# A change to a kernel

A Trainium2 kernel in raw Bass. Each change is traced through the code before it is run; then its result is given, and at the end why.

## The inputs

From the reference program:

~~~python
kernel_name = 'mk_adaln_d2_jaxref_r4_989a66'
~~~

The reference program's inputs, by name, type and shape:

~~~text
L0_attn_x: float32 [8, 1024, 256]
L0_attn_W_qkv: float32 [256, 768]
L0_attn_W_out: float32 [256, 256]
L0_ffn_w_gate: float32 [704, 256]
L0_ffn_w_up: float32 [704, 256]
L0_ffn_w_down: float32 [256, 704]
L0_c: float32 [8, 256]
L0_wmod: float32 [256, 1536]
L1_attn_W_in: float32 [1024, 256]
L1_attn_conv_w: float32 [512, 1, 4]
L1_attn_conv_b: float32 [512]
L1_attn_W_x: float32 [96, 512]
L1_attn_W_dt: float32 [512, 64]
L1_attn_b_dt: float32 [512]
L1_attn_log_A: float32 [512, 16]
L1_attn_D_param: float32 [512]
L1_attn_W_out: float32 [256, 512]
L1_attn_ln_w: float32 [256]
L1_attn_ln_b: float32 [256]
L1_ffn_base_W: float32 [256, 256]
L1_ffn_base_b: float32 [256]
L1_ffn_shared_A: float32 [16, 256]
L1_ffn_shared_B: float32 [256, 16]
L1_ffn_routed_A: float32 [6, 16, 256]
L1_ffn_routed_B: float32 [6, 256, 16]
L1_ffn_router_W: float32 [6, 256]
L1_ffn_router_b: float32 [6]
L1_c: float32 [8, 256]
L1_wmod: float32 [256, 1536]
~~~

## The kernel

This version passes the check below. Parts that the changes do not touch are left out, as marked.

~~~python
import math
from contextlib import ExitStack
import numpy as np
import concourse.bass as bass
from concourse import mybir
F32 = mybir.dt.float32
BF16 = mybir.dt.bfloat16
I32 = mybir.dt.int32
ALU = mybir.AluOpType
ACT = mybir.ActivationFunctionType
AX = mybir.AxisListType
P = 128
T, D = 1024, 256
KD = D // P
QT = T // P
NH, HD = 16, 16
CH = 512
CT = CH // P
HG = 4
NG = NH // HG
# ... lines 21 to 23 left out
NROW = NPROD * HD
EDGE = 64
NEDGE = T // EDGE
KROWS = NROW + 2 * NPART + NEDGE
# ... lines 28 to 30 left out
SA, CA, GA, SB, CB, GB = range(6)
Q_PARTS = (0, 0, 1, 0, 2, 1)
K_PARTS = (0, 1, 0, 2, 0, 1)
class At:
# ... lines 35 to 38 left out
    def times(self, n, c=0):
        if isinstance(self.base, int):
            return n * (self.base * self.unroll + self.k) + c
        assert n * self.k + c >= 0
        return self.base * (n * self.unroll) + (n * self.k + c)
    def over(self, n, m=1, c=0):
        assert self.unroll % n == 0
        v = m * (self.k // n) + c
        if isinstance(self.base, int):
            return self.base * (m * self.unroll // n) + v
        assert v >= 0
        return self.base * (m * self.unroll // n) + v
def wait(eng, sem, value):
    if not isinstance(value, int) or value > 0:
        eng.wait_ge(sem, value)
# ... lines 54 to 64 left out
def setup(nc, A, S, K):
    sems = []
    with ExitStack() as local:
        def sb(name, shape, dt=F32):
            return local.enter_context(nc.sbuf_tensor(name, shape, dt))
        def sem(name):
            sems.append(nc.alloc_semaphore(name=name))
            return sems[-1]
        B = A["L0_c"].shape[0]
        psT = [local.enter_context(nc.psum_tensor(f"psT{i}", [P, 512], F32)) for i in range(4)]
# ... lines 75 to 125 left out
        def _(act):
# ... lines 127 to 129 left out
            for i, rows in enumerate((K["QS"], K["KS"])):
                rows = rows[NROW:KROWS, :, :, :].rearrange("p g h t -> p (g h) t")
# ... lines 132 to 195 left out
def project_qkv(nc, A, S, K):
    sems = []
    with ExitStack() as local:
        def sb(name, shape, dt=F32):
            return local.enter_context(nc.sbuf_tensor(name, shape, dt))
        def ps(name, shape, dt=F32):
            return local.enter_context(nc.psum_tensor(name, shape, dt))
        def sem(name):
            sems.append(nc.alloc_semaphore(name="a_" + name))
            return sems[-1]
        B = A["L0_attn_x"].shape[0]
        total = B * T // CH
        U = 2
# ... lines 209 to 216 left out
        xn = sb("a_xn", [P, 2, CT, D])
        hT = sb("a_hT", [P, 2, KD, CH])
        part = sb("a_part", [P, 2, NPART, 4, CH], BF16)
        rest = sb("a_rest", [P, 4, CH])
# ... lines 221 to 224 left out
        w_in, x_in = sem("w_in"), [sem("x_in0"), sem("x_in1")]
        st_done, mv_done, rs_step, rs_done = sem("st_done"), sem("mv_done"), sem("rs_step"), sem("rs_done")
# ... lines 227 to 230 left out
        stored, half_set, ones_set = [sem("stored0"), sem("stored1")], sem("half"), sem("ones")
# ... lines 232 to 237 left out
        def _(sp):
            sp.dma_start(wqkv[:, :, :], A["L0_attn_W_qkv"].rearrange("(k p) n -> p k n", p=P)).then_inc(w_in, 16)
            def load(at):
                sl = at.k % 2
                wait(sp, xn_done, at.times(1, -1))
                sp.dma_start(x[:, sl, :, :], xin[bass.ds(at.times(CH), CH), :].rearrange("(t p) d -> p t d", p=P)).then_inc(x_in[sl], 16)
            def step(f, g, c):
# ... lines 245 to 256 left out
                if c is not None:
                    sl = c.k % 2
                    tokens = bass.ds(c.times(CH), CH)
# ... lines 260 to 399 left out
def attend(nc, A, S, K):
    sems = []
    with ExitStack() as local:
        def sb(name, shape, dt=F32):
            return local.enter_context(nc.sbuf_tensor(name, shape, dt))
        def ps(name, shape, dt=F32):
            return local.enter_context(nc.psum_tensor(name, shape, dt))
        def sem(name):
            sems.append(nc.alloc_semaphore(name="b_" + name))
            return sems[-1]
        B = A["L0_attn_x"].shape[0]
        NQ = HG * QT
        total = B * NG
# ... lines 413 to 444 left out
        def units(eng, step):
            def at(n):
# ... lines 447 to 470 left out
        def _(sp):
            for half in range(2):
                sp.sem_inc(o_st[half], 16)
            def load(m):
                wait(sp, pv_done, m.times(QT, -QT * (NG - 1)))
                load_unit(sp, S, K, m.k % NG, m.over(NG))
# ... lines 477 to 487 left out
            def step(m, u):
# ... lines 489 to 493 left out
                turned = turned_before(u)
# ... lines 495 to 530 left out
        def _(pe):
# ... lines 532 to 580 left out
            def step(m, u):
                turned, joined = turned_before(u), joined_before(m, u)
# ... lines 583 to 604 left out
        def _(act):
# ... lines 606 to 613 left out
            def step(m, u):
                turned, joined = turned_before(u), joined_before(m, u)
# ... lines 616 to 631 left out
        def _(dve):
# ... lines 633 to 639 left out
            def normalise(u):
                g, o = u.k % NG, turned_rows()
                wait(dve, r_done, u.times(1, 1))
                if g % 2 == 0:
                    wait(dve, o_st[g // 2], u.over(NG, 16, 16))
                dve.tensor_tensor(O[:, :, g * HG * HD:(g + 1) * HG * HD].rearrange("p t (h c) -> p t h c", h=HG), o[:, :, :, 0:HD],
                                  rden[:, :, :].unsqueeze(3).to_broadcast([P, QT, HG, HD]), ALU.mult).then_inc(o_done, 1)
            def step(m, u):
                turned = turned_before(u)
# ... lines 649 to 672 left out
FF = 704
KF = -(-FF // P)
FR = FF - (KF - 1) * P
# ... lines 676 to 682 left out
def prepare(nc, A, S, K):
    sems = []
    with ExitStack() as local:
        def sb(name, shape, dt=F32):
            return local.enter_context(nc.sbuf_tensor("w_" + name, shape, dt))
        def sem(name):
            sems.append(nc.alloc_semaphore(name="w_" + name))
            return sems[-1]
        gate, up, down = sb("gate", [P, KF, D]), sb("up", [P, KF, D]), sb("down", [P, KD, FF])
# ... lines 692 to 697 left out
        psT = [local.enter_context(nc.psum_tensor(f"w_psT{i}", [P, 512], F32)) for i in range(8)]
        ffn_in, turn_in, pads, q_step, q_done, tr, ev, bias_in = (sem(n) for n in ("ffn_in", "turn_in", "pads", "q_step", "q_done", "tr", "ev", "bias_in"))
# ... lines 700 to 721 left out
        for n, w in enumerate((gate, up)):
            for r in range(KF):
                rows = P if r < KF - 1 else FR
# ... lines 725 to 755 left out
        def _(pe):
            pe.wait_ge(turn_in, 16 * (14 + KD * NQB))
            for j, (src, dst) in enumerate(turns):
# ... lines 759 to 762 left out
                rows, cols = src.shape
                pe.transpose(psT[j % 8][0:cols, 0:rows], src, K["ident"][0:rows, 0:rows]).then_inc(tr, 1)
        @block.scalar
        def _(act):
            for j, (src, dst) in enumerate(turns):
                rows, cols = src.shape
                act.wait_ge(tr, j + 1)
                turned = psT[j % 8][0:cols, 0:rows]
                if len(dst.shape) == 3:
                    turned = turned.rearrange("p (i q) -> p i q", q=QB)
# ... lines 773 to 804 left out
def feed_forward(nc, A, S, K):
    sems = []
    with ExitStack() as local:
        def sb(name, shape, dt=F32):
            return local.enter_context(nc.sbuf_tensor("c_" + name, shape, dt))
        def ps(name, shape):
            return local.enter_context(nc.psum_tensor("c_" + name, shape, F32))
        def sem(name):
            sems.append(nc.alloc_semaphore(name="c_" + name))
            return sems[-1]
        B = A["L0_attn_x"].shape[0]
        total, U, FIRST = B * QT, 2 * QT, 12
        LAGS = LAG_E, LAG_N, LAG_D, LAG_B, LAG_H, LAG_Q, LAG_C, LAG_O, LAG_S, LAG_V = 1, 2, 3, 5, 6, 7, 8, 9, 10, 11
        XS, OS = 16, 4
# ... lines 819 to 822 left out
        gated, xn, h = sb("gated", [P, 2, D]), sb("xn", [P, 2, D]), sb("h", [P, 2, D])
        st, mv, rstd, nmr, half = sb("st", [P, 2, 6]), sb("mv", [P, 2, 2]), sb("rstd", [P, 2, 1]), sb("nmr", [P, 2, 1]), sb("half", [P, 1])
        eps, minus, floor = sb("eps", [P, 1]), sb("minus", [P, 1]), sb("floor", [P, 1])
        NB_, HB_ = D // FB, FF // FB
# ... lines 827 to 829 left out
        ha, hs, hi, hv, he, hq = sb("ha", [P, 2, HB_]), sb("hs", [P, 2, HB_]), sb("hi", [P, 2, HB_]), sb("hv", [P, 2, FF]), sb("he", [P, 2, FF]), sb("hq", [P, 4, FF])
        hqT = sb("hqT", [P, 2, KF, P])
        out_g, unread, x2_sum = sb("outg", [P, 2, D]), sb("unread", [P, 2, D]), sb("x2_sum", [P, 2, 1])
        p_tr, p_wo, p_gu, p_hT, p_dn = ps("tr", [P, 2, KD, P]), ps("wop", [P, D]), ps("gu", [P, 3 * 512]), ps("hT", [P, 2, 512]), ps("dn", [P, D])
        w_in, m_in, gb_in, t_in = sem("w_in"), [sem("m_in0"), sem("m_in1")], [sem("gb_in0"), sem("gb_in1")], [sem(f"t_in{i}") for i in range(4)]
        o_tr, oT_done, wo_mm, gated_d, x1_done = sem("o_tr"), sem("oT"), sem("wo_mm"), sem("gated"), sem("x1")
        st_done, mv_done, rs_step, rs_done, xn_done, h_step, h_done, half_s = (sem(n) for n in ("st", "mv", "rs_step", "rs", "xn", "h_step", "h", "half"))
        xa_d, xs_d, xr_d, xi_d, xv_d, xe_d, xm_d, xt_d, xr2_d, xq_d = (sem(n) for n in ("xa", "xs", "xrec", "xi", "xv", "xe", "xm", "xt", "xround", "xq"))
        q_tr, xqT_d, gu_mm, sg_d, hh_d = sem("q_tr"), sem("xqT"), sem("gu_mm"), sem("sg"), sem("hh")
        ha_d, hs_d, hr_d, hi_d, hv_d, he_d, hm_d, ht_d, hr2_d, hq_d = (sem(n) for n in ("ha", "hs", "hrec", "hi", "hv", "he", "hm", "ht", "hround", "hq"))
        h_tr, hqT_d, dn_mm, og_d, x2_d = sem("h_tr"), sem("hqT"), sem("dn_mm"), sem("outg"), sem("x2")
        sum_d, neg_d, var_d = sem("x2_sum"), sem("x2_neg"), sem("x2_var")
        stored, passed = [sem(f"stored{i}") for i in range(XS)], sem("passed")
        block = local.enter_context(nc.Block())
        def row(at, v):
            return mrow[:, at.k // QT % 2, v - GA, :]
# ... lines 846 to 851 left out
        def _(sp):
            sp.dma_start(w_o[:, :, :], A["L0_attn_W_out"].rearrange("(k p) n -> p k n", p=P)).then_inc(w_in, 16)
            def load(n):
                if n.k % QT == 0:
                    wait(sp, h_done, n.times(1, -QT))
                    sp.dma_start(mrow[:, n.k // QT % 2, :, :].rearrange("p v d -> p (v d)"),
                                 S["mod"][bass.ds(n.over(QT), 1), 0, GA:GB, :].rearrange("b v d -> b (v d)").to_broadcast([P, 3 * D])).then_inc(m_in[n.k // QT % 2], 16)
                wait(sp, o_tr, n.times(1, 1 - OS))
                sp.dma_start(o[:, n.k % OS, :], S["o"][bass.ds(n.times(P), P), :]).then_inc(t_in[n.k % 4], 16)
                wait(sp, stored[n.k % XS], n.over(XS, 16))
                wait(sp, var_d, n.times(1, 1 - XS))
                sp.dma_start(x[:, n.k % XS, :], xin[bass.ds(n.times(P), P), :]).then_inc(t_in[n.k % 4], 16)
# ... lines 864 to 1087 left out
DN, NS, DR, TAPS = 512, 16, 64, 4
MD = DN // P
# ... lines 1090 to 1093 left out
QB = 32
NQB = P // QB
POOL_C = (0, 3, 6, 11)
DVE_C = tuple(n for n in range(NS) if n not in POOL_C)
SUMS = [[n for n in DVE_C if n + 2 == i] + [n for n in POOL_C if n + 3 == i] for i in range(NS + 2)]
SUM_ORDER = [n for sums in SUMS for n in sums]
HS, BG, BS = 4, 2, 3
def state_space(nc, A, S, K):
    sems = []
    with ExitStack() as local:
        def sb(name, shape, dt=F32):
            return local.enter_context(nc.sbuf_tensor("d_" + name, shape, dt))
        def ps(name, shape):
            return local.enter_context(nc.psum_tensor("d_" + name, shape, F32))
        def sem(name):
            sems.append(nc.alloc_semaphore(name="d_" + name))
            return sems[-1]
        B = A["L0_attn_x"].shape[0]
        total, U = B * T // CH, 2 * T // CH
# ... lines 1113 to 1129 stand in the diff
        conv_w, conv_b, b_dt, Dp = sb("conv_w", [P, MD, TAPS]), sb("conv_b", [P, MD, 1]), sb("b_dt", [P, MD, 1]), sb("Dp", [P, MD, 1])
        decay, eye, diag, cdiag = sb("decay", [P, MD, NS]), sb("eye", [P, QB]), sb("diag", [P, MD, QB]), sb("cdiag", [P, MD, TAPS, P])
        y, dA, pC, pf = ps("y", [P, NQB, CH]), ps("dA", [P, 2, CH]), ps("C", [P, CH]), ps("f", [P, CH])
        w_in, const, set_up, x_in, e_in, m_in = sem("w_in"), sem("const"), sem("set_up"), sem("x_in"), sem("e_in"), [sem("m_in0"), sem("m_in1")]
        g_in = [sem("g_in0"), sem("g_in1")]
# ... lines 1135 to 1147 stand in the diff
        def roles(at, is_front, s):
            f = at if s < total and is_front else None
            return f, *((at.back(lag) if s >= lag and (not isinstance(at.base, int) or s - lag < total) else None) for lag in (1, 2, 3))
        def product(c, n):
            return dBu[:, c.times(NS, n) % BS, :, :]
        def run(eng, *turns):
            def step(at, is_front, s):
                f, q, c, e = roles(at, is_front, s)
                for n in range(NS):
# ... lines 1157 to 1165 left out
        def _(sp):
# ... lines 1167 to 1174 left out
            def tokens(at):
                return bass.ds(at.times(CH), CH)
            def tiles(t):
                return t.rearrange("(t p) d -> p t d", p=P)
# ... lines 1179 to 1184 stand in the diff
                    sp.dma_start(mrow[:, f.k // 2 % 2, SA:CA + 1, :].rearrange("p v d -> p (v d)"),
                                 S["mod"][bass.ds(f.over(2), 1), 1, SA:CA + 1, :].rearrange("b v d -> b (v d)").to_broadcast([P, 2 * D])).then_inc(m_in[f.k // 2 % 2], 16)
                wait_before(sp, front_mm, f.times(NF, TR + KD - NF), passed)
                sp.dma_start(x[:, :, :], tiles(S["x2"][tokens(f), :])).then_inc(x_in, 16)
            def spread_next(c, g):
                if c is not None:
                    wait(sp, dBu_d, c.times(2 * NS, 2 * BG * (g - 1)))
                    spread_b(c, g)
            def step(at, is_front, s):
                f, q, c, e = roles(at, is_front, s)
                if f is not None:
                    load(f)
# ... lines 1197 to 1199 left out
                if f is not None:
                    wait(sp, h1_d, f.times(1, 1))
                    sp.dma_start(tiles(S["r"][tokens(f), :]), h1[:, :, :]).then_inc(h1_st, 16)
                spread_next(c, 5)
# ... lines 1204 to 1227 stand in the diff
        @block.tensor
# ... lines 1229 to 1241 stand in the diff
                    spread_c(c, n - 1)
                if n == 0 and e is not None:
                    spread_c(e, NS - 1)
                if n == 2 and c is not None:
                    wait(pe, silu_u, c.times(1, 1))
                    wait_before(pe, yz_d, c.times(1, 0), passed)
                    sum_blocks(lambda i, m: diag[i * QB:(i + 1) * QB, m, :], u, True, False).then_inc(y0_mm, 1)
            def sum_blocks(weights, values, start, stop):
                for i in range(NQB):
                    for m in range(MD):
                        last = pe.matmul(y[m * QB:(m + 1) * QB, i, :], weights(i, m), values[i * QB:(i + 1) * QB, m, :], start=start, stop=stop)
                return last
            def sum_state(c, n):
                if n in POOL_C:
                    wait_before(pe, hC_pool, c.times(len(POOL_C), POOL_C.index(n) + 1), passed)
                else:
                    wait_before(pe, hC_dve, c.times(len(DVE_C), DVE_C.index(n) + 1), passed)
                sum_blocks(lambda i, m: eye[i * QB:(i + 1) * QB, :], h[:, n % HS, :, :], False, n == SUM_ORDER[-1]).then_inc(y_mm, 1)
            def sums(c, e, n):
                if n + NS < len(SUMS) and e is not None:
                    for j in SUMS[n + NS]:
# ... lines 1263 to 1266 left out
            def output(e, j):
                if isinstance(e.base, int) and e.base * U + e.k + 2 >= total:
                    pe.wait_ge(act_read, NF * total)
                else:
# ... lines 1271 to 1277 stand in the diff
                    for i in range(NQB):
                        last = pe.matmul(p, dtu[:, e.k % 2, i, t * P:(t + 1) * P], K["w_outT"][:, i, :], start=False, stop=(i == NQB - 1))
                last.then_inc(out_mm, 1)
            def bank(q, i):
                wait(pe, act_read, q.times(NF, i))
                if i == WX:
                    wait(pe, ag_d, q.times(2, -3))
                if i == GT:
                    wait(pe, ag_d, q.times(2, -2))
# ... lines 1287 to 1326 left out
        def _(act):
# ... lines 1328 to 1330 left out
            def step_decay(c, n, m):
                if n == 0 and m == 0:
                    wait(act, dt_d, c.times(1, 1))
                wait(act, scanned, c.times(NS * MD, MD * n + m - 1))
                act.activation(dA[:, m % 2, :], dt[:, c.k % 2, m, :], ACT.Exp, scale=decay[:, m, n:n + 1]).then_inc(dA_d, 1)
# ... lines 1336 to 1357 stand in the diff
                        step_decay(c, n, m)
            def normalise(f, j, tiles):
                if 0 in tiles:
                    if j == 0:
                        wait(act, sx, 1 if f.base == 0 and f.k == 0 else 2)
                        wait(act, x_in, f.times(16, 16))
                    else:
                        wait(act, rs, f.times(1, 1))
                        wait(act, h_mul, f.times(1, 1))
                        wait(act, h1_d, f.times(1, 1))
                src = x if j == 0 else h1
                for t in tiles:
                    n = (f.base * U + f.k) * CT + t
                    bias, scale = (nmr_x[:, n:n + 1], rstd_x[:, n:n + 1]) if j == 0 else (nmr[:, t:t + 1], rstd[:, t:t + 1])
                    last = act.activation(x[:, t, :], src[:, t, :], ACT.Identity, bias=bias, scale=scale)
                if CT - 1 in tiles:
                    last.then_inc(xn1 if j == 0 else xn2, 1)
# ... lines 1375 to 1377 left out
            def turned(f, k):
                wait(act, front_mm, f.times(NF, 0))
                act.activation(xnT[:, k, :], bank(f, TR + k), ACT.Identity, bias=ln_b[:, k, :], scale=ln_w[:, k, :]).then_inc(act_read, 1)
            def carry(f):
# ... lines 1382 to 1404 left out
            def gate(q, m):
                p = bank(q, GT + m)
                if m == 0:
                    wait(act, yz_d, q.times(1, -1))
                act.activation(z[:, q.k % 2, m, :], p, ACT.Copy).then_inc(act_read, 1)
            def take_x(q):
                wait(act, lo_d, q.times(1, 0))
                wait(act, b_st, q.times(16, 0))
# ... lines 1413 to 1425 stand in the diff
                    wait(act, dA_d, q.times(NS * MD, -NS * MD))
                    wait(act, dtu_d, q.times(1, 0))
                act.activation(dt[:, q.k % 2, m, :], p, ACT.Relu, bias=b_dt[:, m, :], scale=-1.0).then_inc(act_read, 1)
            def grow(q):
                d = dt[:, q.k % 2, :, :]
                wait(act, act_read, q.times(NF, DT + MD))
# ... lines 1432 to 1436 left out
            def last_gate(c):
                if isinstance(c.base, int) and c.base * U + c.k == total - 1:
                    silu_gate(c)
            run(act, first_two,
# ... lines 1441 to 1464 stand in the diff
                if n == 0:
                    wait(pool, dtu_d, c.times(1, 1))
                if n % BG == 0:
                    g = n // BG
                    wait(pool, b_in[g % 2], c.times(8 * NS // BG, 16 * (g // 2) + 16))
                for j in range(2):
                    wait(pool, scanned, c.times(NS * MD, MD * (n - BS) + 2 * j + 2))
                    pool.tensor_tensor(product(c, n)[:, 2 * j:2 * j + 2, :], dtu[:, c.k % 2, 2 * j:2 * j + 2, :],
                                       Bn[:, n // BG % 2, n % BG, :].unsqueeze(1).to_broadcast([P, 2, CH]), ALU.mult).then_inc(dBu_d, 1)
                if n - 2 in POOL_C:
                    weigh(c, n - 2)
            pool.tensor_tensor(rstd_x[:, :], K["x2_var"][:, :], eps[:, :], ALU.add).then_inc(sx_step, 1)
# ... lines 1477 to 1482 left out
            scale_bias_x(slice(0, CT), 0)
            def scale_bias(f):
                wait(pool, stat, f.times(2, 2))
                wait(pool, xn2, f.times(1, 0))
                pool.tensor_tensor(rstd[:, :], mv[:, :, 1], eps[:, 0:CT], ALU.add).then_inc(rs_step, 1)
                pool.tensor_tensor(nmr[:, :], mv[:, :, 0], minus[:, :], ALU.mult).then_inc(rs_step, 1)
                wait(pool, rs_step, f.times(3, 2))
                pool.tensor_tensor(rstd[:, :], rstd[:, :], half[:, 0:CT], ALU.pow).then_inc(rs_step, 1)
                wait(pool, rs_step, f.times(3, 3))
                pool.tensor_tensor(nmr[:, :], nmr[:, :], rstd[:, :], ALU.mult).then_inc(rs, 1)
            def scale_bias_first(f):
# ... lines 1494 to 1502 stand in the diff
            def step_input(q):
                wait(pool, dt_d, q.times(1, 1))
# ... lines 1505 to 1516 stand in the diff
                dve.memset(t[:, :], value).then_inc(const, 1)
            for i in range(3):
# ... lines 1519 to 1523 left out
            dve.tensor_scalar(b_dt[:, :, :], b_dt[:, :, :], -1.0, V_MAX, ALU.mult, ALU.add).then_inc(const, 1)
            for m in range(MD):
# ... lines 1526 to 1531 left out
            def scan(c, e, n):
                if c is None:
                    return
                here = SUM_ORDER.index((n - HS) % NS) + 1
                wait(dve, y_mm, c.times(NS, here if n >= HS else here - NS))
                if c.k % 2:
                    wait(dve, last_put, c.over(2, NS, n + 1))
                for m in range(MD):
                    if m % 2 == 0:
                        wait(dve, dBu_d, c.times(2 * NS, 2 * n + m // 2 + 1))
                    wait(dve, dA_d, c.times(NS * MD, MD * n + m + 1))
# ... lines 1543 to 1549 stand in the diff
                dve.tensor_tensor(h[:, n % HS, :, :], h[:, n % HS, :, :], pC[:, :].unsqueeze(1).to_broadcast([P, MD, CH]), ALU.mult).then_inc(hC_dve, 1)
            def weigh_before(c, e, n):
                if n == 0 and e is not None:
                    weigh(e, NS - 1)
                if n - 1 in DVE_C and c is not None:
                    weigh(c, n - 1)
            def stats(f):
                wait(dve, h1_d, f.times(1, 1))
                wait(dve, stat, f.times(2))
                for t in range(CT):
                    last = dve.bn_stats(st[:, t, :], h1[:, t, :])
                last.then_inc(stat, 1)
                wait(dve, stat, f.times(2, 1))
                wait_before(dve, rs, f.times(1), passed)
# ... lines 1564 to 1589 stand in the diff
                wait(dve, dBu_d, e.times(2 * NS, 2 * NS))
                dve.tensor_tensor(dtu[:, e.k % 2, :, :], y[:, :, :], z[:, e.k % 2, :, :], ALU.mult).then_inc(yz_d, 1)
            def gate_out(e, j):
                wait(dve, g_in[e.k // 2 % 2], e.over(4, 16, 16))
                wait(dve, out_mm, e.times(2, j + 1))
# ... lines 1595 to 1602 stand in the diff
NHW = NA + 1
def experts(nc, A, S, K):
    sems = []
    with ExitStack() as local:
        def sb(name, shape, dt=F32):
            return local.enter_context(nc.sbuf_tensor("e_" + name, shape, dt))
        def ps(name, shape):
            return local.enter_context(nc.psum_tensor("e_" + name, shape, F32))
        def sem(name):
            sems.append(nc.alloc_semaphore(name="e_" + name))
# ... lines 1613 to 1621 stand in the diff
        rb = sb("rb", [P, NE])
        lg, mx, ex, sm, g = sb("lg", [P, CT, NE]), sb("mx", [P, CT]), sb("ex", [P, 2, CT, NE]), sb("sm", [P, CT]), sb("g", [P, CT, 2 * NE])
        top, pair, rep, wsum, w = sb("top", [P, CT, 8]), sb("pair", [P, CT, 8]), sb("rep", [P, CT, 2 * NE]), sb("wsum", [P, CT]), sb("w", [P, CT, NE])
# ... lines 1625 to 1631 stand in the diff
        NSOFT, NPICK = 3, 11
        LAG_G, LAG_D, LAG_C = 1, 2, 3
        def chunks(step):
            for s in range(total + LAG_C):
                step(*(s - lag if 0 <= s - lag < total else None for lag in (0, LAG_G, LAG_D, LAG_C)))
        def tiles(t, n):
            return t.unsqueeze(2).to_broadcast([P, CT, n])
        @block.sync
        def _(sp):
# ... lines 1641 to 1647 stand in the diff
            def step(f, g_, d, c):
# ... lines 1649 to 1656 stand in the diff
            chunks(step)
            for i in range(XS):
                sp.wait_ge(stored[i], 16 * total // XS)
# ... lines 1660 to 1692 left out
        def _(act):
            def step(f, g_, d, c):
# ... lines 1695 to 1697 left out
                if c is not None:
                    wait(act, hw_tr, c + 1)
                    wait(act, o_mm, c - 1)
                    act.activation(hwT[:, c % 2, :], p_hw[0:NHW, :], ACT.Copy).then_inc(hwT_d, 1)
                if f is not None:
                    sl = f % 2
                    wait(act, rs, f + 1)
                    wait(act, tr_d, f - 1)
                    for t in range(CT):
                        last = act.activation(xn[:, sl, t, :], x[:, f % XS, t, :], ACT.Identity, bias=nmr[:, sl, t:t + 1], scale=rstd[:, sl, t:t + 1])
                    last.then_inc(xn_d, 1)
            chunks(step)
# ... lines 1710 to 1715 stand in the diff
                    wait(pool, stat, 2 * f + 2)
                    wait(pool, xn_d, f - 1)
                    pool.tensor_tensor(rstd[:, sl, :], mv[:, sl, :, 1], eps[:, :], ALU.add).then_inc(rs_step, 1)
                    pool.tensor_tensor(nmr[:, sl, :], mv[:, sl, :, 0], minus[:, :], ALU.mult).then_inc(rs_step, 1)
                    wait(pool, rs_step, 3 * f + 2)
                    pool.tensor_tensor(rstd[:, sl, :], rstd[:, sl, :], half[:, :], ALU.pow).then_inc(rs_step, 1)
                    wait(pool, rs_step, 3 * f + 3)
                    pool.tensor_tensor(nmr[:, sl, :], nmr[:, sl, :], rstd[:, sl, :], ALU.mult).then_inc(rs, 1)
# ... lines 1724 to 1729 stand in the diff
            for t, value in ((half, -0.5), (eps, EPS), (minus, -1.0)):
                dve.memset(t[:, :], value).then_inc(const, 1)
# ... lines 1732 to 1738 left out
            def step(f, g_, d, c):
# ... lines 1740 to 1742 left out
                    done += 1
                    ins.then_inc(soft2, 1)
# ... lines 1745 to 1751 stand in the diff
                    wait(dve, a_mm, d + 1)
                    wait(dve, ex_d, d)
                    dve.tensor_tensor(lg[:, :, :], p_a[:, d % 2, :, NA:NA + NE], rb[:, :].unsqueeze(1).to_broadcast([P, CT, NE]), ALU.add).then_inc(soft, 1)
# ... lines 1755 to 1758 left out
                if f is not None:
                    for t in range(2, CT):
                        last = dve.bn_stats(st[:, f % 2, t, :], x[:, f % XS, t, :])
                    last.then_inc(stat, 1)
# ... lines 1763 to 1810 left out
                if c is not None:
                    wait(dve, g_in[c // 2 % GS], c // 2 // GS * 16 + 16)
                    wait(dve, o_mm, c + 1)
                    wait(dve, out_d, c - 1)
                    dve.tensor_tensor(og[:, c % 2, :, :], p_o[:, :, :], gate[:, c // 2 % GS, :].unsqueeze(1).to_broadcast([P, CT, D]), ALU.mult).then_inc(og_d, 1)
# ... lines 1816 to 1820 left out
          "L1_ffn_shared_B", "L1_ffn_routed_A", "L1_ffn_routed_B", "L1_ffn_router_W", "L1_ffn_router_b", "L1_c", "L1_wmod"]
def build(nc, A, out):
# ... lines 1823 to 1829 stand in the diff
            return {n: stack.enter_context(nc.sbuf_tensor(n, shape, dt)) for n, (shape, dt) in shapes.items()}
        K = kept(ctx, {"ident": ([P, P], F32), "ident_bf": ([P, P], BF16), "mask_qk": ([P, CH], F32), "mask_bf": ([P, P], BF16),
                       "sa0": ([P, KD, B], F32), "ca0": ([P, KD, B], F32), "sb1": ([P, KD, B], F32), "cb1": ([P, KD, B], F32)})
        with ExitStack() as rows:
            K.update(kept(rows, {"QS": ([P, NG, HG, T], BF16), "KS": ([P, NG, HG, T], BF16), "V": ([P, NG, QT, HG * VW], F32), "alp": ([P, NPART, P], BF16)}))
# ... lines 1835 to 1851 left out
def kernel(**inputs):
# ... lines 1853 to 1858 left out
    shape = given["L0_attn_x"].shape
    given["alibi"] = alibi_rows()
    arrays, A = {}, {}
    for name, a in given.items():
        arrays[f"in_{name}_dram"] = a
        A[name] = nc.dram_tensor(f"in_{name}_dram", a.shape, _mybir.dt.from_np(a.dtype), kind="ExternalInput").ap()
# ... lines 1865 to 1868 left out
~~~

## The check

Each version is built for the chip and then run in the instruction-level simulator with its race detector on. The run must end, and the outputs must be finite and agree with the reference within bounds. A version can fail by a data race, a semaphore race, a deadlock, NaN or inf, wrong values, a read of memory that it has not written, or a refusal by the build. The simulator fills memory that was never written with NaN and refuses most reads of bytes that still belong to an earlier tile.

## Change 1, to the kernel above

~~~diff
--- before.py
+++ after.py
@@ -1113,17 +1113,17 @@
         TR, IN, CV, WX, DT, GT = 0, KD, KD + MD, KD + 2 * MD, KD + 2 * MD + 1, KD + 3 * MD + 1
         NF = GT + MD
         mrow = sb("mrow", [P, 2, 3, D])
-        x, h1, xnT, x2e, h1e = sb("x", [P, CT, D]), sb("h1", [P, CT, D]), sb("xnT", [P, KD, CH]), sb("x2e", [P, CT, D]), sb("h1e", [P, CT, D])
+        x, h1, xnT, h1e = sb("x", [P, CT, D]), sb("h1", [P, CT, D]), sb("xnT", [P, KD, CH]), sb("h1e", [P, CT, D])
         st, mv, rstd, nmr, half = sb("st", [P, CT, 6]), sb("mv", [P, CT, 2]), sb("rstd", [P, CT]), sb("nmr", [P, CT]), sb("half", [P, B * QT])
         rstd_x, nmr_x = sb("rstd_x", [P, B * QT]), sb("nmr_x", [P, B * QT])
         eps, minus, sixteen, growth, v_max = sb("eps", [P, B * QT]), sb("minus", [P, CT]), sb("sixteen", [P, B * QT]), sb("growth", [P, 1]), sb("v_max", [P, 1])
         xi, u, z = sb("xi", [P, MD, TAPS - 1 + CH]), sb("u", [P, MD, CH]), sb("z", [P, 2, MD, CH])
         dt, dtu = sb("dt", [P, 2, MD, CH]), sb("dtu", [P, 2, MD, CH])
         xb, rest = sb("xb", [96, CH]), sb("rest", [96, CH])
-        mid = sb("mid", [96, CH], BF16)
+        mid, lo = sb("mid", [96, CH], BF16), sb("lo", [96, CH], BF16)
         bc = sb("bc", [96, 2, CH], BF16)
         pick = sb("pick", [96, 32], BF16)
-        Bn, Cn = sb("Bn", [P, 2, BG, CH]), sb("Cn", [P, 2, CH])
+        Bn, Cn = sb("Bn", [P, 2, BG, CH]), sb("Cn", [P, len(POOL_C), CH])
         dBu, h = sb("dBu", [P, BS, MD, CH]), sb("h", [P, HS, MD, CH])
         last_h = sb("last_h", [P, NS, MD, 1])
         ln_w, ln_b = sb("ln_w", [P, KD, 1]), sb("ln_b", [P, KD, 1])
@@ -1135,13 +1135,13 @@
         stat, rs_step, rs, xn1, h_mul, h1_d, xn2, h1_st, passed = (
             sem(n) for n in ("stat", "rs_step", "rs", "xn1", "h_mul", "h1", "xn2", "h1_st", "passed"))
         front_mm, act_read, carried, silu_u, silu_z = (sem(n) for n in ("front_mm", "act_read", "carried", "silu_u", "silu_z"))
-        hi_d, rest_d, mid_d, lo_d, mid_put = (sem(n) for n in ("hi", "rest", "mid", "lo", "mid_put"))
+        hi_d, rest_d, mid_d, lo_d, mid_put, lo_put = (sem(n) for n in ("hi", "rest", "mid", "lo", "mid_put", "lo_put"))
         exp_d, dt_d, dtu_d = (sem(n) for n in ("exp", "dt", "dtu"))
-        b_st, b_in = sem("b_st"), [sem("b_in0"), sem("b_in1")]
-        c_mm, c_ev, dA_d, dBu_d, scanned, last_put, hC_dve, hC_pool, y0_mm, y_mm = (
-            sem(n) for n in ("c_mm", "c_ev", "dA", "dBu", "scanned", "last_put", "hC_dve", "hC_pool", "y0_mm", "y_mm"))
+        b_st, b_in, cn_in = sem("b_st"), [sem("b_in0"), sem("b_in1")], [sem(f"cn_in{j}") for j in range(len(POOL_C))]
+        c_mm, dA_d, dBu_d, scanned, last_put, hC_dve, hC_pool, y0_mm, y_mm = (
+            sem(n) for n in ("c_mm", "dA", "dBu", "scanned", "last_put", "hC_dve", "hC_pool", "y0_mm", "y_mm"))
         sx_step, sx = sem("sx_step"), sem("sx")
-        yz_d, out_mm, ag_d, x3_d, stored = sem("yz"), sem("out_mm"), sem("ag"), sem("x3"), sem("stored")
+        yz_d, out_mm, ag_d, stored = sem("yz"), sem("out_mm"), sem("ag"), sem("stored")
         block = local.enter_context(nc.Block())
         def row(at, v, n=CT):
             return mrow[:, at.k // 2 % 2, v, :].unsqueeze(1).to_broadcast([P, n, D])
@@ -1179,6 +1179,9 @@
             def spread_b(at, g):
                 rows = S["bs"][g * BG:(g + 1) * BG, tokens(at)]
                 sp.dma_start(Bn[:, g % 2, :, :], rows.rearrange("(o n) t -> o n t", o=1).to_broadcast([P, BG, CH])).then_inc(b_in[g % 2], 16)
+            def spread_c(at, j):
+                row = NS + POOL_C[j]
+                sp.dma_start(Cn[:, j, :], S["bs"][row:row + 1, tokens(at)].to_broadcast([P, CH])).then_inc(cn_in[j], 16)
             def load(f):
                 if f.k % 2 == 0:
                     wait_before(sp, h1_d, f.times(1, -2), passed)
@@ -1204,24 +1207,31 @@
                 spread_next(c, 6)
                 if q is not None:
                     wait(sp, act_read, q.times(NF, WX + 1))
-                    sp.dma_start(S["bs"][:, tokens(q)], xb[DR:DR + NS, :]).then_inc(b_st, 16)
+                    sp.dma_start(S["bs"][:, tokens(q)], xb[DR:DR + 2 * NS, :]).then_inc(b_st, 16)
                 spread_next(c, 7)
                 if q is not None:
                     wait(sp, b_st, q.times(16, 16))
+                    for j in range(len(POOL_C) - 1):
+                        if c is not None:
+                            wait(sp, hC_pool, c.times(len(POOL_C), j + 1))
+                        spread_c(q, j)
                     for g in range(2):
                         if c is not None:
                             wait(sp, dBu_d, c.times(2 * NS, 2 * (NS - BG + BG * g)))
                         spread_b(q, g)
+                        if g == 0:
+                            if c is not None:
+                                wait(sp, hC_pool, c.times(len(POOL_C), len(POOL_C)))
+                            spread_c(q, len(POOL_C) - 1)
                 if e is not None:
-                    wait(sp, x3_d, e.times(1, 1))
-                    sp.dma_start(tiles(S["x3"][tokens(e), :]), x2e[:, :, :]).then_inc(stored, 16)
+                    wait(sp, ag_d, e.times(2, 2))
+                    sp.dma_start(tiles(S["a3"][tokens(e), :]), h1e[:, :, :]).then_inc(stored, 16)
                 if c is not None:
                     wait(sp, stored, c.times(16))
                     wait(sp, h1_st, c.times(16, 16))
                     sp.dma_start(h1e[:, :, :], tiles(S["r"][tokens(c), :])).then_inc(e_in, 16)
-                    sp.dma_start(x2e[:, :, :], tiles(S["x2"][tokens(c), :])).then_inc(e_in, 16)
                 if f is not None and f.k % 2 == 0:
-                    wait(sp, x3_d, f.times(1, -2))
+                    wait(sp, ag_d, f.times(2, -4))
                     sp.dma_start(mrow[:, f.k // 2 % 2, GA, :], S["mod"][bass.ds(f.over(2), 1), 1, GA, :].to_broadcast([P, D])).then_inc(g_in[f.k // 2 % 2], 16)
             pipeline(sp, step, total, U, U, 3)
             sp.wait_ge(stored, 16 * total)
@@ -1229,13 +1239,12 @@
         def _(pe):
             pe.wait_ge(set_up, 1)
             def spread_c(c, n):
-                if n == 0:
-                    wait(pe, lo_d, c.times(1, 1))
+                if n in POOL_C:
+                    return
+                if n == DVE_C[0]:
+                    wait(pe, lo_put, c.times(1, 1))
                     wait(pe, mid_put, c.times(1, 1))
-                if (n - 1) % NS in POOL_C:
-                    wait(pe, c_ev, c.times(len(POOL_C), POOL_C.index(n - 1) + 1))
-                else:
-                    wait(pe, hC_dve, c.times(len(DVE_C), sum(i < n for i in DVE_C)))
+                wait(pe, hC_dve, c.times(len(DVE_C), DVE_C.index(n)))
                 pe.matmul(pC[:, :], pick[:, NS + n:NS + n + 1].to_broadcast([96, P]), bc[:, c.k % 2, :], start=True, stop=True).then_inc(c_mm, 1)
             def spread(c, e, n):
                 if n > 0 and c is not None:
@@ -1271,7 +1280,7 @@
                     wait(pe, act_read, e.times(NF, 2 * NF + (GT if j else CV + MD)))
                 wait(pe, ag_d, e.times(2, j))
                 wait(pe, yz_d, e.times(1, 1))
-                wait(pe, e_in, e.times(32, 32))
+                wait(pe, e_in, e.times(16, 16))
                 for t in (2 * j, 2 * j + 1):
                     p = pf[:, t % 2 * D:t % 2 * D + D]
                     pe.matmul(p, K["ident"][:, :], h1e[:, t, :], start=True, stop=False)
@@ -1336,22 +1345,14 @@
             def keep_last(c, n):
                 wait(act, scanned, c.times(NS * MD, MD * n + MD))
                 act.activation(last_h[:, n, :, :], h[:, n % HS, :, CH - 1:CH], ACT.Copy).then_inc(last_put, 1)
-            def evacuate_c(c, n):
-                j = POOL_C.index(n)
-                wait(act, c_mm, c.times(NS, n + 1))
-                wait(act, hC_pool, c.times(len(POOL_C), j - 1))
-                act.activation(Cn[:, j % 2, :], pC[:, :], ACT.Copy).then_inc(c_ev, 1)
             def first_two(c, e, n):
                 if c is not None:
                     for m in (0, 1):
                         step_decay(c, n, m)
                 if n == 0 and e is not None and e.k % 2 == 0:
                     keep_last(e, NS - 1)
-                if n > 0 and c is not None:
-                    if c.k % 2 == 0:
-                        keep_last(c, n - 1)
-                    if n - 1 in POOL_C:
-                        evacuate_c(c, n - 1)
+                if n > 0 and c is not None and c.k % 2 == 0:
+                    keep_last(c, n - 1)
             def last_two(c, e, n):
                 if c is not None:
                     for m in (2, 3):
@@ -1413,13 +1414,16 @@
                 act.activation(xb[:, :], bank(q, WX)[0:96, :], ACT.Copy).then_inc(act_read, 1)
             def split_hi(q):
                 wait(act, act_read, q.times(NF, WX + 1))
-                wait(act, c_mm, q.times(NS, -NS))
+                wait(act, c_mm, q.times(len(DVE_C), -len(DVE_C)))
                 act.activation(bc[DR:96, q.k % 2, :], xb[DR:96, :], ACT.Copy).then_inc(hi_d, 1)
             def split_mid(q):
                 wait(act, rest_d, q.times(1, 1))
                 act.activation(mid[DR:96, :], rest[DR:96, :], ACT.Copy).then_inc(mid_d, 1)
                 wait(act, mid_d, q.times(1, 1))
                 act.activation(bc[32:DR, q.k % 2, :], mid[DR:96, :], ACT.Copy).then_inc(mid_put, 1)
+            def put_lo(q):
+                wait(act, lo_d, q.times(1, 1))
+                act.activation(bc[0:32, q.k % 2, :], lo[DR:96, :], ACT.Copy).then_inc(lo_put, 1)
             def below(q, m):
                 p = bank(q, DT + m)
                 if m == 0:
@@ -1441,24 +1445,24 @@
                 ({0: last_gate},
                  {0: lambda q: inner(q, 1), 1: lambda q: inner(q, 2), 2: lambda q: inner(q, 3), 8: take_x, 9: lambda q: below(q, 1), 10: lambda q: below(q, 3), 11: step_size,
                   13: lambda q: gate(q, 1), 14: lambda q: gate(q, 3)},
-                 {4: lambda f: normalise(f, 0, (2, 3)), 11: lambda f: normalise(f, 1, (1,)), 12: lambda f: normalise(f, 1, (3,)), 14: carry, 15: lambda f: turned(f, 1)}),
+                 {4: lambda f: normalise(f, 0, (2, 3)), 12: lambda f: normalise(f, 1, (1,)), 13: lambda f: normalise(f, 1, (3,)), 14: carry, 15: lambda f: turned(f, 1)}),
                 last_two,
                 ({},
                  {2: lambda q: convolved(q, 0), 3: lambda q: convolved(q, 1),
                   4: lambda q: convolved(q, 2), 5: lambda q: convolved(q, 3), 6: silu, 8: lambda q: (below(q, 0), split_hi(q)), 9: lambda q: below(q, 2),
-                  10: grow, 11: split_mid, 12: lambda q: gate(q, 0), 13: lambda q: gate(q, 2)},
-                 {3: lambda f: normalise(f, 0, (0, 1)), 10: lambda f: normalise(f, 1, (0,)), 11: lambda f: normalise(f, 1, (2,)),
+                  10: grow, 11: split_mid, 12: lambda q: gate(q, 0), 13: lambda q: gate(q, 2), 15: put_lo},
+                 {3: lambda f: normalise(f, 0, (0, 1)), 11: lambda f: normalise(f, 1, (0,)), 12: lambda f: normalise(f, 1, (2,)),
                   14: lambda f: turned(f, 0), 15: lambda f: inner(f, 0)}))
         @block.gpsimd
         def _(pool):
             pool.wait_ge(set_up, 1)
             def weigh(c, n):
                 j = POOL_C.index(n)
-                wait(pool, c_ev, c.times(len(POOL_C), j + 1))
+                wait(pool, cn_in[j], c.times(16, 16))
                 wait(pool, scanned, c.times(NS * MD, MD * n + MD))
                 if c.k % 2 == 0:
                     wait(pool, last_put, c.over(2, NS, n + 1))
-                pool.tensor_tensor(h[:, n % HS, :, :], h[:, n % HS, :, :], Cn[:, j % 2, :].unsqueeze(1).to_broadcast([P, MD, CH]), ALU.mult).then_inc(hC_pool, 1)
+                pool.tensor_tensor(h[:, n % HS, :, :], h[:, n % HS, :, :], Cn[:, j, :].unsqueeze(1).to_broadcast([P, MD, CH]), ALU.mult).then_inc(hC_pool, 1)
             def unit(c, e, n):
                 if c is None:
                     return
@@ -1494,9 +1498,11 @@
                 scale_bias(f)
                 if f.base == 0 and f.k == 0:
                     scale_bias_x(slice(CT, B * QT), 1)
-            def shift(f):
+            def modulate(f):
+                wait(pool, m_in[f.k // 2 % 2], f.over(4, 16, 16))
+                wait(pool, xn1, f.times(1, 1))
+                pool.tensor_tensor(x[:, :, :], x[:, :, :], row(f, CA), ALU.mult).then_inc(h_mul, 1)
                 wait(pool, h_mul, f.times(1, 1))
-                wait(pool, m_in[f.k // 2 % 2], f.over(4, 16, 16))
                 wait(pool, xn2, f.times(1, 0))
                 wait(pool, h1_st, f.times(16))
                 pool.tensor_tensor(h1[:, :, :], x[:, :, :], row(f, SA), ALU.add).then_inc(h1_d, 1)
@@ -1505,12 +1511,20 @@
                 wait(pool, silu_u, q.times(1, 1))
                 wait(pool, out_mm, q.times(2, -2))
                 pool.tensor_tensor(dtu[:, q.k % 2, :, :], dt[:, q.k % 2, :, :], u[:, :, :], ALU.mult).then_inc(dtu_d, 1)
-            def finish(e):
-                wait(pool, e_in, e.times(32, 32))
-                wait(pool, ag_d, e.times(2, 2))
-                pool.tensor_tensor(x2e[:, :, :], x2e[:, :, :], h1e[:, :, :], ALU.add).then_inc(x3_d, 1)
+            def split_rest(q):
+                rows = slice(DR, 96)
+                wait(pool, hi_d, q.times(1, 1))
+                wait(pool, mid_d, q.times(1, 0))
+                wait(pool, lo_d, q.times(1, 0))
+                pool.tensor_tensor(rest[rows, :], xb[rows, :], bc[rows, q.k % 2, :], ALU.subtract).then_inc(rest_d, 1)
+            def split_lo(q):
+                rows = slice(DR, 96)
+                wait(pool, mid_d, q.times(1, 1))
+                wait(pool, rest_d, q.times(1, 1))
+                wait(pool, lo_put, q.times(1, 0))
+                pool.tensor_tensor(lo[rows, :], rest[rows, :], mid[rows, :], ALU.subtract).then_inc(lo_d, 1)
             run(pool, unit,
-                ({15: finish}, {14: step_input}, {6: shift, 8: scale_bias_first}))
+                ({}, {10: split_rest, 14: lambda q: (step_input(q), split_lo(q))}, {6: modulate, 9: scale_bias_first}))
         @block.vector
         def _(dve):
             for t, value in ((half, -0.5), (eps, EPS), (minus, -1.0), (sixteen, 16.0), (growth, GROWTH), (v_max, V_MAX)):
@@ -1543,7 +1557,7 @@
                     start = 0.0 if c.k % 2 == 0 else last_h[:, n, m, :]
                     dve.tensor_tensor_scan(h[:, n % HS, m, :], dA[:, m % 2, :], product(c, n)[:, m, :], start, ALU.mult, ALU.add).then_inc(scanned, 1)
             def weigh(c, n):
-                wait(dve, c_mm, c.times(NS, n + 1))
+                wait(dve, c_mm, c.times(len(DVE_C), DVE_C.index(n) + 1))
                 wait(dve, scanned, c.times(NS * MD, MD * n + MD))
                 if c.k % 2 == 0:
                     wait(dve, last_put, c.over(2, NS, n + 1))
@@ -1564,26 +1578,11 @@
                 for t in range(CT):
                     last = dve.bn_aggr(mv[:, t, :], st[:, t, :])
                 last.then_inc(stat, 1)
-            def modulate(f):
-                wait(dve, m_in[f.k // 2 % 2], f.over(4, 16, 16))
-                wait(dve, xn1, f.times(1, 1))
-                dve.tensor_tensor(x[:, :, :], x[:, :, :], row(f, CA), ALU.mult).then_inc(h_mul, 1)
             def clear(f):
                 if f.k % 2:
                     return
                 wait(dve, front_mm, f.times(NF, CV + MD - NF))
                 dve.memset(xi[:, :, 0:TAPS - 1], 0.0).then_inc(carried, 1)
-            def split_rest(q):
-                rows = slice(DR, 96)
-                wait(dve, hi_d, q.times(1, 1))
-                wait(dve, mid_d, q.times(1, 0))
-                wait(dve, lo_d, q.times(1, 0))
-                dve.tensor_tensor(rest[rows, :], xb[rows, :], bc[rows, q.k % 2, :], ALU.subtract).then_inc(rest_d, 1)
-            def split_lo(q):
-                rows = slice(DR, 96)
-                wait(dve, mid_d, q.times(1, 1))
-                wait(dve, rest_d, q.times(1, 1))
-                dve.tensor_tensor(bc[0:32, q.k % 2, :], rest[rows, :], mid[rows, :], ALU.subtract).then_inc(lo_d, 1)
             def gate_y(e):
                 wait(dve, y_mm, e.times(NS, NS))
                 wait(dve, silu_z, e.times(1, 1))
@@ -1595,8 +1594,8 @@
                 dve.tensor_tensor(h1e[:, 2 * j:2 * j + 2, :], pf[:, :].rearrange("p (t d) -> p t d", d=D), row(e, GA, 2), ALU.mult).then_inc(ag_d, 1)
             run(dve, scan, weigh_before,
                 ({1: gate_y, 6: lambda e: gate_out(e, 0), 11: lambda e: gate_out(e, 1)},
-                 {9: split_rest, 12: split_lo},
-                 {4: modulate, 6: stats, 13: clear}))
+                 {},
+                 {7: stats, 13: clear}))
     release(nc, sems)
 NE, RK = 6, 16
 NA = RK + NE * RK
@@ -1613,9 +1612,10 @@
             return sems[-1]
         B = A["L0_attn_x"].shape[0]
         total = B * T // CH
-        XS, HS_, GS = 8, 4, 4
+        XS, HS_, GS, AS = 8, 4, 4, 4
         out = S["out"]
         gate = sb("gate", [P, GS, D])
+        a = sb("a", [P, AS, CT, D])
         x, xn, hT = sb("x", [P, XS, CT, D]), sb("xn", [P, 2, CT, D]), sb("hT", [P, HS_, KD, CH])
         st, mv, rstd, nmr, half = sb("st", [P, 2, CT, 6]), sb("mv", [P, 2, CT, 2]), sb("rstd", [P, 2, CT]), sb("nmr", [P, 2, CT]), sb("half", [P, CT])
         eps, minus = sb("eps", [P, CT]), sb("minus", [P, CT])
@@ -1625,7 +1625,7 @@
         hw, hwT, og = sb("hw", [P, 2, CT, NHW]), sb("hwT", [NHW, 2, CH]), sb("og", [P, 2, CT, D])
         p_tr, p_a, p_hw, p_o = ps("tr", [P, KD, CH]), ps("a", [P, 2, CT, P]), ps("hwp", [P, CH]), ps("o", [P, CT, D])
         rb_in, const, x_in, g_in = sem("rb_in"), sem("const"), [sem(f"x_in{i}") for i in range(XS)], [sem(f"g_in{i}") for i in range(GS)]
-        stat, rs_step, rs, xn_d, tr_d, hT_d, a_mm = (sem(n) for n in ("stat", "rs_step", "rs", "xn", "tr", "hT", "a_mm"))
+        x3_d, stat, rs_step, rs, xn_d, tr_d, hT_d, a_mm = (sem(n) for n in ("x3", "stat", "rs_step", "rs", "xn", "tr", "hT", "a_mm"))
         soft, ex_d, soft2, hw_d, hw_tr, hwT_d, o_mm, og_d, out_d = (sem(n) for n in ("soft", "ex", "soft2", "hw", "hw_tr", "hwT", "o_mm", "og", "out"))
         stored = [sem(f"stored{i}") for i in range(XS)]
         block = local.enter_context(nc.Block())
@@ -1641,7 +1641,9 @@
             sp.dma_start(rb[:, :], A["L1_ffn_router_b"].rearrange("(o e) -> o e", o=1).to_broadcast([P, NE])).then_inc(rb_in, 16)
             def load(n):
                 wait(sp, stored[n % XS], n // XS * 16)
-                sp.dma_start(x[:, n % XS, :, :], S["x3"][n * CH:(n + 1) * CH, :].rearrange("(t p) d -> p t d", p=P)).then_inc(x_in[n % XS], 16)
+                sp.dma_start(x[:, n % XS, :, :], S["x2"][n * CH:(n + 1) * CH, :].rearrange("(t p) d -> p t d", p=P)).then_inc(x_in[n % XS], 16)
+                wait(sp, x3_d, n - AS + 1)
+                sp.dma_start(a[:, n % AS, :, :], S["a3"][n * CH:(n + 1) * CH, :].rearrange("(t p) d -> p t d", p=P)).then_inc(x_in[n % XS], 16)
                 if n % 2 == 0:
                     wait(sp, og_d, n - 2 * (GS - 1))
                     sp.dma_start(gate[:, n // 2 % GS, :], S["mod"][n // 2:n // 2 + 1, 1, GB, :].to_broadcast([P, D])).then_inc(g_in[n // 2 % GS], 16)
@@ -1649,8 +1651,9 @@
                 if f == 0:
                     load(0)
                     load(1)
-                if f is not None and f + 2 < total:
-                    load(f + 2)
+                    load(2)
+                if f is not None and f + 3 < total:
+                    load(f + 3)
                 if c is not None:
                     wait(sp, out_d, c + 1)
                     sp.dma_start(out[c * CH:(c + 1) * CH, :].rearrange("(t p) d -> p t d", p=P), x[:, c % XS, :, :]).then_inc(stored[c % XS], 16)
@@ -1710,6 +1713,10 @@
         @block.gpsimd
         def _(pool):
             pool.wait_ge(const, 8)
+            def join(n):
+                wait(pool, x_in[n % XS], n // XS * 32 + 32)
+                pool.tensor_tensor(x[:, n % XS, :, :], x[:, n % XS, :, :], a[:, n % AS, :, :], ALU.add).then_inc(x3_d, 1)
+            join(0)
             def step(f, g_, d, c):
                 if f is not None:
                     sl = f % 2
@@ -1724,6 +1731,8 @@
                 if c is not None:
                     wait(pool, og_d, c + 1)
                     pool.tensor_tensor(x[:, c % XS, :, :], x[:, c % XS, :, :], og[:, c % 2, :, :], ALU.add).then_inc(out_d, 1)
+                if f is not None and f + 1 < total:
+                    join(f + 1)
             chunks(step)
         @block.vector
         def _(dve):
@@ -1745,7 +1754,7 @@
                 def pick_wait():
                     wait(dve, soft2, NPICK * d + done)
                 if f is not None:
-                    wait(dve, x_in[f % XS], f // XS * 16 + 16)
+                    wait(dve, x3_d, f + 1)
                     for t in range(2):
                         dve.bn_stats(st[:, f % 2, t, :], x[:, f % XS, t, :])
                 if d is not None:
@@ -1823,7 +1832,7 @@
     B = A["L0_attn_x"].shape[0]
     S = {"out": out.rearrange("b t d -> (b t) d")}
     for name, shape, dt in (("mod", [B, 2, 6, D], F32), ("parts", [NPART, 2 * D, B * T], BF16), ("v", [B * T, NH * VW], F32),
-                            ("o", [B * T, D], F32), ("x2", [B * T, D], F32), ("x3", [B * T, D], F32), ("r", [B * T, D], F32), ("bs", [NS, B * T], F32)):
+                            ("o", [B * T, D], F32), ("x2", [B * T, D], F32), ("a3", [B * T, D], F32), ("r", [B * T, D], F32), ("bs", [2 * NS, B * T], F32)):
         S[name] = nc.dram_tensor("scratch_" + name, shape, dt, kind="Internal").ap()
     with ExitStack() as ctx:
         def kept(stack, shapes):
~~~

### Trace

1. Hunks in order.
- state_space buffers: `x2e` removed, `lo` [96,CH] BF16 added, `Cn` goes from 2 slots to 4.
- Semaphores: `lo_put` and `cn_in[0..3]` added, `c_ev` and `x3_d` removed.
- sync: new `spread_c(at, j)` loads C rows from `S["bs"]`, whose store grows to 32 rows. `h1e` is stored to `a3`, `e_in` rises 16 per chunk, and the `GA` load waits on `ag_d`.
- tensor: `spread_c` skips POOL_C, and `c_mm` counts 12 per chunk.
- scalar: `evacuate_c` removed, `put_lo` added, second `normalise` one turn later.
- gpsimd: `weigh` reads `Cn[:, j]`. `modulate`, `split_rest`, `split_lo` arrive, `finish` leaves.
- vector: those three leave, `stats` moves to turn 7.
- experts: `a` with AS=4, `join`, `x3_d`, loads one chunk further ahead. Scratch: `a3`, and `bs` of 2*NS rows.

2. Do the C rows match? `pick[:, NS + n]` selects C at row 16+n of each 32-row block of `bc`. The store sends `xb[DR:DR + 2 * NS, :]`, partitions 64..95, to bs rows 0..31. `row = NS + POOL_C[j]` gives 16, 19, 22, 27, all below 32. The read follows `wait(sp, b_st, q.times(16, 16))`, so the DRAM write has landed. `take_x` still waits on `b_st` before overwriting `xb`. The rows match and are ordered.

3. `Cn` reuse. Chunk 0 is loaded at s=1 with c None. At s=2, q=1 and c=0: j=0 waits hC_pool 1, j=1 waits 2, j=2 waits 3, and j=3 waits 4. Pool's `weigh(0, n)` needs cn_in[j] ≥ 16, raised in the previous step. At chunk 5 the wait is 96 and the slot release is hC_pool ≥ 16+j+1. Each semaphore has one load in flight, as the next waits for the consumer of the last.

4. Can the sync queue block? The hC_pool 4 wait follows the dBu wait for 28. Pool produces dBu for n=13, then weighs n=11, in turn 13. Nothing there needs a load still behind it: groups up to 7 were issued by `spread_next(c, 7)`. The early store waits on h1_d before group 5. Pool's turn 6 needs only group 3, and its `xn1` comes from Act turn 4. No cycle.

5. Does pC lose protection with `c_ev` gone? DVE_C = 1,2,4,5,7,8,9,10,12,13,14,15. Only Vector now reads pC. `spread_c(c, 1)` waits hC_dve 12c, and n=4 waits 12c+2, the weighs of 1 and 2. The Vector wait is c_mm 12c+index+1. `split_hi` waits 12(q-1), all matmuls through chunk q-2, which used the same bc slot. The counts are consistent.

6. The split on GpSimd. `split_rest` reads and writes partitions 64..95 throughout, and `split_lo` keeps `lo[rows]` on the same partitions. No operand is in PSUM, which GpSimd cannot reach. The move to `bc[0:32]` is done by Act, as the mid part already does. rest reuse: `mid_d` q and `lo_d` q. lo reuse: `lo_put` q. mid reuse: `take_x` waits lo_d q before `split_mid(q)`. PE reads bc after lo_put and mid_put; mid_put follows rest_d, which follows hi_d.

7. Turn order of that chain: Act 8 (hi), Pool 10 (rest), Act 11 (mid), Pool 14 (lo), Act 15 (put), PE turn 2 of the next step. Pool turn 10 needs scans only through n=7. Act turn 11 therefore cannot be what Pool awaits. Pool's adjacent instructions that depend on each other carry waits: `rest_d`, `h_mul`, `rs_step`. That matters, since the Trainium skill's GPSIMD page says consecutive Pool instructions are not a barrier between cores.

8. `modulate` at Pool turn 6: xn1 is raised at Act turn 4. The multiply raises h_mul, which is awaited before the add. The add waits on xn2 and h1_st for the previous h1 readers. `stats` at Vector turn 7 waits on h1_d, and Pool turn 9 waits on stat.

Does `normalise` ending at Act turn 13 trap PE? PE's lines are partly left out. However, `bank` makes every front product wait for act_read of the one before on the single bank `pf`. The transposes for f therefore already follow gate(q,3), at Act turn 14. The delay adds no wait before that.

9. Output store. The sync engine waits ag_d e.times(2, 2), then stores h1e. The next h1e load waits stored 16·c, which covers e. PE waits e_in 16 per chunk, and one DMA now feeds it. The GA wait 2f-4 covers chunks through f-3, and the old pair in that slot is f-4 and f-3. A register-based negative value is asserted against in `times`. With a register base `f.times(1, -2)` needs k ≥ 2, and then 2k-4 ≥ 0.

10. Experts, loads. `x_in` gets 32 per visit; `join` waits n//8*32+32, so both full loads have landed. Load 4 waits x3_d 1, join(0) done, before taking a's slot 0. Load 8 waits stored[0] ≥ 16: chunk 0 is stored in step 3, and load 8 is issued in step 5. The gate wait og_d f-3 is met by Vector in step f-1, which needs no load from step f.

11. Experts, join order. Pool does join(0) first, then join(f+1) at the end of step f, so each of 0..total-1 is joined once. Vector step f needs join(f), at the end of Pool step f-1. That needs og_d of chunk f-4, which Vector gives in step f-1. Act reads x after rs, Pool adds in place after og_d, and the store follows out_d. Values: x2 plus gated a3 is the former x3.

12. Names: `sb("a", ...)` and `ps("a", ...)` both produce "e_a", one in SBUF and one in PSUM. Would the build object? The printed lines show no rule on repeated names, and the Trainium skill does not say. The neighbour `ps("hwp")` beside `sb("hw")` hints at avoidance. This stays a real uncertainty, not a shown fault.

13. Space. state_space gives back 4096 B for `x2e` and takes 4096 for Cn and 1024 for lo, net +1024 per partition. Its total cannot be formed, as weight lines are left out. Experts adds 16384 to a phase with far smaller buffers. PSUM is unchanged.

14. Weighing. No data fault, cycle or semaphore miscount was found. The riskiest new access is GpSimd's read of `Cn[:, j, :]`, closed by `wait(pool, cn_in[j], c.times(16, 16))` with the hC_pool waits in sync. The shared name "e_a" is the remaining doubt. The forecast is a pass.

Verdict before the run: it passes the check (chance of passing: 66 in 100).

### Result

The version was refused by the build.

~~~text
ValueError: Tensor name 'e_a' already used (TensorDebugInfo(tensor_name='e_a', format='NHCW', shape=VecI64([128, 4, 4, 256])))
  line 1875, in kernel: build(nc, A, out)
  line 1857, in build: experts(nc, A, S, K)
  line 1626, in experts: p_tr, p_a, p_hw, p_o = ps("tr", [P, KD, CH]), ps("a", [P, 2, CT, P]), ps("hwp", [P, CH]), ps("o", [P, CT, D])
  line 1609, in ps: return local.enter_context(nc.psum_tensor("e_" + name, shape, F32))
~~~

## Trying a fix

Step 12 left this open: `sb("a", [P, AS, CT, D])` takes "e_a" with shape 128, 4, 4, 256, and `ps("a", [P, 2, CT, P])` then asks for it again. One namespace serves both memories. Renaming the added buffer suffices; no other printed tensor name repeats.

~~~diff
--- before.py
+++ after.py
@@ -1616,5 +1616,5 @@
         out = S["out"]
         gate = sb("gate", [P, GS, D])
-        a = sb("a", [P, AS, CT, D])
+        a = sb("add_in", [P, AS, CT, D])
         x, xn, hT = sb("x", [P, XS, CT, D]), sb("xn", [P, 2, CT, D]), sb("hT", [P, HS_, KD, CH])
         st, mv, rstd, nmr, half = sb("st", [P, 2, CT, 6]), sb("mv", [P, 2, CT, 2]), sb("rstd", [P, 2, CT]), sb("nmr", [P, 2, CT]), sb("half", [P, CT])
~~~

The SBUF buffer becomes "e_add_in", which no printed tensor uses, so `ps("a", ...)` is the first to take "e_a". Size, slots and waits stay as they were. The refusal came before the simulator ran, so a race or stall in the longer chains of state_space could still show. The counts of `hC_pool`, `c_mm`, `cn_in` and `x3_d` agree on the printed lines, which favours a pass. Chance of passing: 77 in 100.

The patched version failed with a data race.

~~~text
RaceCondition: Serialization hazard (Pool instruction with Q7 core 4 reading SBUF partitions 64-79 then Pool instruction with Q7 core 0 reading SBUF partitions 64-79): the earlier instruction is Pool instruction #1705 and engine Pool is only synchronized with Pool instructions through #1704 when the current instruction issues; two Q7 cores both reading, or both writing, the same 16 SBUF partitions at the same time can corrupt data and hang the Pool engine (seen on trn2 hardware). Make the Pool engine wait for the earlier instruction's completion before it issues the current one.
Earlier instruction:
I-38620 :  PL TensorTensor wait:S[d_rs_step]>=6 out=[dt.float32@d_nmr_set:[[4, 128], [1, 4]]] in=[dt.float32@d_nmr_set:[[4, 128], [1, 4]], dt.float32@d_rstd_set:[[4, 128], [1, 4]]] op=AluOpType.mult  update:S[d_rs]++1
Current instruction:
[cut]
~~~

### A second try, on top of the first

The name fault is gone; a race it hid shows. The current instruction is cut. The earlier one, #1705, is the last multiply of `scale_bias(1)`: `d_rs_step` reaches 3·1+3 = 6. In that step `c` is None, so `unit` returns and Pool next issues `split_rest(0)`. That starts at partition 64, so core 0 serves 64-79, which core 4 serves in a start-0 instruction. Moving the splits to Pool set this off. The same slip recurs where `split_rest` follows product 10, `split_lo` follows `step_input`, and start-0 work follows either split. Each change of start partition needs Pool to await its previous completion: `rs`, `dBu_d`, `dtu_d`, then `rest_d` and `lo_d`. Waits keep the splits on Pool.

~~~diff
--- before.py
+++ after.py
@@ -1476,4 +1476,6 @@
                     pool.tensor_tensor(product(c, n)[:, 2 * j:2 * j + 2, :], dtu[:, c.k % 2, 2 * j:2 * j + 2, :],
                                        Bn[:, n // BG % 2, n % BG, :].unsqueeze(1).to_broadcast([P, 2, CH]), ALU.mult).then_inc(dBu_d, 1)
+                if n == 10:
+                    wait(pool, dBu_d, c.times(2 * NS, 2 * n + 2))
                 if n - 2 in POOL_C:
                     weigh(c, n - 2)
@@ -1495,4 +1497,5 @@
                 wait(pool, rs_step, f.times(3, 3))
                 pool.tensor_tensor(nmr[:, :], nmr[:, :], rstd[:, :], ALU.mult).then_inc(rs, 1)
+                wait(pool, rs, f.times(1, 1))
             def scale_bias_first(f):
                 scale_bias(f)
@@ -1518,4 +1521,5 @@
                 wait(pool, lo_d, q.times(1, 0))
                 pool.tensor_tensor(rest[rows, :], xb[rows, :], bc[rows, q.k % 2, :], ALU.subtract).then_inc(rest_d, 1)
+                wait(pool, rest_d, q.times(1, 1))
             def split_lo(q):
                 rows = slice(DR, 96)
@@ -1523,5 +1527,7 @@
                 wait(pool, rest_d, q.times(1, 1))
                 wait(pool, lo_put, q.times(1, 0))
+                wait(pool, dtu_d, q.times(1, 1))
                 pool.tensor_tensor(lo[rows, :], rest[rows, :], mid[rows, :], ALU.subtract).then_inc(lo_d, 1)
+                wait(pool, lo_d, q.times(1, 1))
             run(pool, unit,
                 ({}, {10: split_rest, 14: lambda q: (step_input(q), split_lo(q))}, {6: modulate, 9: scale_bias_first}))
~~~

Every switch between start 0 and start 64 on Pool now follows a wait for the instruction just issued. Each wait counts only increments that Pool has already issued, so it adds no cycle, and no offset is negative in a register-based loop. The cover rests on `run` calling `unit` before the turn tables, which is likely but left out. A later race in the longer chains, or one in experts, could still have been hidden. Chance of passing: 77 in 100.

The patched version passed the check.

The run confirms the rename and the five waits together; none of the waits was tried alone, and the patched version was not run on a chip. The patch cures both faults and keeps the splits on Pool, giving up overlap between Pool's cores. The `rs` wait is not needed wherever product 10 follows, since the `dBu_d` wait then covers it. "Pool next issues `split_rest(0)`" rests on `run`'s left-out lines.

## Why change 1 failed

The deciding rule comes from the build's refusal: SBUF and PSUM tensors share one set of names, at least while they are open. Both helpers of `experts` add the same prefix and enter their tensors on one `ExitStack`, so the first was still open. Before the change no SBUF tensor of the phase was called `"a"`.

The second rule is about Pool's cores. In a Pool compute instruction the cores are counted from the start partition of the operand. Two instructions with different starts can therefore put different cores on the same 16 partitions, and where both read or both write them the later one has to wait for the completion of the earlier one even where it uses none of its data. Before the change both splits ran on Vector, which has no such cores, and the Pool instructions printed for `state_space` all started at partition 0.

On a chip. The build refuses this version, so no program exists and nothing reaches a chip.

The trace in hindsight. Step 12 found the pair of names and then left the matter as "a real uncertainty, not a shown fault". What was assumed is that a name may repeat when the memories differ. The printed code leaned the other way. From `prepare` on, the helpers of each phase shown give its tensors a prefix, and `experts` itself has `ps("hwp", [P, CH])` beside `sb("hw", ...)`, a suffix with no other evident purpose. Step 12 noticed that hint and did not let it decide.

Steps 6 and 7 missed the second fault. Step 6 checked that the operands of each split keep to partitions 64 to 95, but not which cores serve them. Step 7 asked for waits between "Pool's adjacent instructions that depend on each other". The hazard needs no dependence: it is enough that a change of start partition puts two cores on the same 16 partitions, both reading or both writing, with no wait for completion between the two instructions. Step 14 then called the `Cn` read the riskiest new access and forecast a pass.

Step 13 is also loose. It speaks of "a phase with far smaller buffers", yet `x` there has 8 × 4 × 256 × 4 = 32768 bytes per partition, twice the 16384 of `a` and as much as `h` in `state_space`. Neither failure was about space.

To carry over. When a change adds a buffer through a helper that prefixes names, compare the full name with every other SBUF and PSUM tensor of the kernel, since this build keeps one set of names for both. When it moves work to GpSimd, compare start partitions with the neighbouring Pool instructions, and see that a wait for completion stands between them wherever the start changes so that different cores read, or write, the same 16 partitions, dependent or not.
